# A change to a kernel

A Trainium2 kernel in raw Bass. Each change is traced through the code before it is run; then its result is given, and at the end why.

## The inputs

From the reference program:

~~~python
kernel_name = 'mk_adj_preln_d1_adj_256_b18c82'
_drawn_inputs = setup_inputs
def setup_inputs(seed: int = 0):
    np.random.seed(seed)
    _w = jnp.asarray
    def _rec_inputs():
        import jax
        import jax.numpy as jnp
        _gk = jax.random.key(seed)
        x = -0.000929 + 1 * jax.random.normal(jax.random.fold_in(_gk, 1), (8192, 256), jnp.float32)
        _w = (1.0 + jnp.arange(8192, dtype=jnp.float32)) ** -0.5
        _w = _w / _w.mean()
        _pij = jnp.clip(0.00195312 * _w[:, None] * _w[None, :], 0.0, 1.0)
        _a = jax.random.uniform(jax.random.fold_in(_gk, 2), (8192, 8192)) < _pij
        _a = jnp.logical_or(_a, jnp.eye(8192, dtype=bool))
        _af = _a.astype(jnp.float32)
        _af = _af * jax.random.uniform(jax.random.fold_in(_gk, 3), (8192, 8192), jnp.float32, 0.05, 1)
        adj = _af
        return x, adj
    x, adj = _rec_inputs()
    def _L0_gnn_setup():
        import jax, jax.numpy as jnp
        import numpy as np
        N = 4096
        IN = 256
        H = 8
        D = 32
        ALPHA = 0.2
        key = jax.random.key(seed)
        ks = jax.random.split(key, 9)
        xav = lambda k, sh: jax.random.normal(k, sh, jnp.float32) * np.float32(np.sqrt(2.0 / (sh[0] + sh[-1])))
        return {'x': jax.random.normal(ks[0], (N, IN), jnp.float32), 'adj_matrix': jax.random.uniform(ks[1], (N, N), jnp.float32), 'W': xav(ks[2], (H * D, IN)), 'We': xav(ks[3], (H, 1)), 'be': jnp.zeros((H,), jnp.float32), 'a_src': xav(ks[4], (H, D)), 'a_dst': xav(ks[5], (H, D)), 'Wr': xav(ks[6], (H * D, IN)), 'br': jnp.zeros((H * D,), jnp.float32)}
    _L0_gnn_all = _L0_gnn_setup()
    _L0_gnn_in = {k: v for k, v in _L0_gnn_all.items() if k in ('W', 'We', 'be', 'a_src', 'a_dst', 'Wr', 'br', )}
    del _L0_gnn_all
    return {
        "x": x,
        "adj": adj,
        "L0_gnn_W": _L0_gnn_in["W"],
        "L0_gnn_We": _L0_gnn_in["We"],
        "L0_gnn_be": _L0_gnn_in["be"],
        "L0_gnn_a_src": _L0_gnn_in["a_src"],
        "L0_gnn_a_dst": _L0_gnn_in["a_dst"],
        "L0_gnn_Wr": _L0_gnn_in["Wr"],
        "L0_gnn_br": _L0_gnn_in["br"],
    }
def setup_inputs(seed=0):
    import zlib
    import numpy as np
    out = dict(_drawn_inputs(seed))
    spreads = {'L0_gnn_be': (0.0, 2.0), 'L0_gnn_br': (0.0, 0.1)}
    factors = {'L0_gnn_We': 2.95, 'L0_gnn_a_src': 2.996}
    for name, (base, spread) in spreads.items():
        noise = np.random.default_rng([zlib.crc32(name.encode()), seed]).standard_normal(out[name].shape)
        drawn = base * np.exp(spread * noise) if base else spread * noise
        out[name] = jnp.asarray(drawn.astype(out[name].dtype))
    for name, factor in factors.items():
        out[name] = (out[name] * factor).astype(out[name].dtype)
    return out
~~~

## The kernel

This version passes the check below. Parts that the changes do not touch are left out, as marked.

~~~python
from contextlib import ExitStack
import numpy as np
import concourse.bass as bass
from concourse import mybir
ALU = mybir.AluOpType
ACT = mybir.ActivationFunctionType
F32 = mybir.dt.float32
U32 = mybir.dt.uint32
I32 = mybir.dt.int32
BF16 = mybir.dt.bfloat16
AX_X = mybir.AxisListType.X
P = 128
N = 8192
IN = 256
H = 8
D = 32
HD = H * D
TILES = N // P
UNITS = TILES // 2
ROW = HD + H
ALPHA = 0.2
EPS = 1e-5
NEG = -1e30
PAD = 8
JBITS = 17
LOW = (1 << JBITS) - 1
GSLOTS = 81
LANES = 4
PIECES = 8
PIECE = N // PIECES
FIRST = 1
HEAD = 9
GROUPS = ((4, (50, 32, 28, 24)),
          (8, (36, 26, 24, 22, 20, 18, 17, 15)),
          (16, (29, 20, 18, 16, 15, 14, 13, 11)),
          (24, (25, 17, 15, 14, 13, 12, 11, 9)),
# ... lines 37 to 47 stand in the diff
KMAX = 8 * (max(DIRECT) // 8 + 1)
VMAX = 8 * max(n for n, _ in SEGS.values())
WIDE = max(len(ks) * (HEAD + 2 * ks[0]) for _, ks in GROUPS)
RANKS = max(len(ks) * (ks[0] + 1) for _, ks in GROUPS)
OUTS = 4
LATE = 3
RES_FIRST = 13
GROUP = 8
HALF = N // 2
QUARTER = N // 4
STEPS = 4 * H
DST_BUFS = 3
TAIL = 51
SMALL_FROM = 50
SMALL = (GSLOTS * ROW - N // 2 - DST_BUFS * QUARTER - 4 * 512) // ROW
MASKED = -2.0 ** 100
PACE = 9.0
ASIDE_HEAD = 5
HOOKED = 6
class Source:
    def __init__(self, t, K, group, place):
        self.t, self.K, self.group, self.place = t, K, group, place
        self.segs, self.power = SEGS[max(a for a in SEGS if a <= t)]
        self.rounds = K // 8 + 1
# ... lines 72 to 78 stand in the diff
        n = self.K - self.act_slots
        cuts = [n * i // self.parts for i in range(self.parts + 1)]
        return list(zip(cuts[:-1], cuts[1:]))
    def slots(self, lo, hi):
        at, n = (self.ring + lo) % self.ring_slots, hi - lo
        first = min(n, self.ring_slots - at)
        return [(lo, at, first)] + ([(lo + first, 0, n - first)] if n > first else [])
    def slot(self, k):
        return self.slots(k, k + 1)[0][1]
class Group:
    def __init__(self, g, t0, ks):
        self.g, self.t0, self.ks, self.n, self.K = g, t0, ks, len(ks), ks[0]
        self.W, self.D = HEAD + 2 * ks[0], ks[0] + 1
        self.first = t0 - FIRST
        self.listed = t0 + self.n - FIRST
def plan():
    sources = [Source(FIRST + i, K, None, None) for i, K in enumerate(DIRECT)]
    units = [Unit(i, K, sources[i], None, None) for i, K in enumerate(DIRECT)]
    groups = []
    for g, (t0, ks) in enumerate(GROUPS):
        group = Group(g, t0, ks)
        groups.append(group)
        for i, K in enumerate(ks):
            sources.append(Source(t0 + i, group.K, group, i))
            units.append(Unit(len(units), K, None, group, i))
    found = [FOUND[u] if u < len(FOUND) else min(len(sources), u + LEAD) for u in range(len(units))]
    for group in groups:
        group.ranked_at = min(u for u in range(len(units)) if found[u] >= group.listed)
        group.placed_at = min(group.ranked_at + 1, group.first - 2)
        group.at_once = group.placed_at == group.ranked_at
        group.dealt_after = min(max(group.placed_at + 1, group.first - 3), group.first - 1)
        group.loaded_after = min(group.dealt_after + 1, group.first - 1)
    at, owner, part_sums, acts, issued = 0, [None] * GSLOTS, 0, 0, 0
    for un in units:
        if un.u == SMALL_FROM:
            at = 0
        un.ring = at
        un.free_at = [owner[un.slot(k)] for k in range(un.K)]
        un.parts_before, un.act_before = part_sums, acts
        for n, (lo, hi) in enumerate(un.dve_parts()):
            for k in range(lo, hi):
                owner[un.slot(k)] = ("part_sum", part_sums + n + 1)
        for k in range(un.K - un.act_slots, un.K):
            owner[un.slot(k)] = ("tile_sum", un.u + 1)
        part_sums += un.parts
        acts += un.act_slots
        at = (at + un.K) % un.ring_slots
        un.gather_seq = issued
        issued += un.K
        if un.u >= LATE:
            units[un.u - LATE].store_seq = issued
            issued += 1
        for group in groups:
            if group.dealt_after == un.u:
                group.deal_seq = issued
                issued += group.n
            if group.loaded_after == un.u:
                group.load_seq = issued
                issued += 1
    for un in units[-LATE:]:
        un.store_seq = issued
# ... lines 140 to 147 stand in the diff
def segments(n, power):
    bounds = [0]
    for s in range(1, n + 1):
        bounds.append(max(bounds[-1] + 8, int(round(N * (s / n) ** power))))
    return bounds
def gat_kernel(nc, x, adj, W, We, be, a_src, a_dst, Wr, br, out):
    table = nc.dram_tensor("table", (N + PAD, ROW), F32, kind="Internal").ap()
    resid = nc.dram_tensor("resid", (N, HD), F32, kind="Internal").ap()
    dst_rows = nc.dram_tensor("dst_rows", (H, N), F32, kind="Internal").ap()
    normed = nc.dram_tensor("normed", (UNITS, P, 2 * IN), F32, kind="Internal").ap()
    with ExitStack() as ctx:
        sources, units, groups, found, steps_taken = plan()
        lists = [nc.dram_tensor(f"lists{group.g}", (group.n * P, group.W), F32, kind="Internal").ap() for group in groups]
        def sb(name, shape, dt=F32):
            return ctx.enter_context(nc.sbuf_tensor(name, shape, dt))
        def sem(name):
            return ctx.enter_context(nc.semaphore(name))
        banks = ctx.enter_context(nc.psum_tensor("banks", [P, 8, 512], F32))
        ps_hnT = banks[:, 0:2, :].rearrange("p u (b n) -> p u b n", b=2)
        ps_hd = banks[:, 2:6, 0:ROW + H].rearrange("p (u b) n -> p u b n", u=2)
        ps_res = banks[:, 4:6, 0:HD]
        ps_dst = banks[:, 6, :]
        ps_w, ps_w2 = banks[:, 6, :], banks[:, 7, :]
        ps_sum = banks[:, 0:2, 0:HD]
        ps_pt = [banks[:, q, :] for q in (2, 3, 6, 7)]
# ... lines 173 to 179 stand in the diff
        eps = sb("eps", [P, 1])
        br_all = sb("br_all", [P, HD])
        be_all = sb("be_all", [P, H])
        we_all = sb("we_all", [P, H])
        seg_base = {(n, w): sb(f"seg_base{n}_{int(10 * w)}", [P, n * 8]) for n, w in sorted({(so.segs, so.power) for so in sources})}
        s_all = sb("s_all", [P, TILES, H])
        flags = sb("flags", [P, TILES])
        flagT = sb("flagT", [TILES, 1])
        flag_row = sb("flag_row", [1, TILES], I32)
        group_row = sb("group_row", [1, TILES // GROUP], I32)
        any_row = sb("any_row", [1, 1], I32)
        adj_sb = sb("adj_sb", [P, 2, N])
        arena = sb("arena", [P, max(GSLOTS * ROW + 4 * WIDE + 2 * IN, 3 * N)])
        gath = arena[:, 0:GSLOTS * ROW].rearrange("p (k r) -> p k r", r=ROW)
        stage, dealt = (arena[:, GSLOTS * ROW + i * 2 * WIDE:GSLOTS * ROW + (i + 1) * 2 * WIDE].rearrange(
            "p (b w) -> p b w", b=2) for i in range(2))
        work = sb("work", [P, max(5 * VMAX + 4 * KMAX, 2 * TILES * D)])
        val8, idx8, jpad, key_lo, key_hi = (work[:, i * VMAX:(i + 1) * VMAX] for i in range(5))
        idx8, jpad, key_lo, key_hi = (w.bitcast(U32) for w in (idx8, jpad, key_lo, key_hi))
        slot_lo, slot_hi = (work[:, 5 * VMAX + i * KMAX:5 * VMAX + (i + 1) * KMAX].bitcast(U32) for i in range(2))
        ahi = sb("ahi", [P, KMAX], U32)
        own = [sb(f"own{i}", [P, HEAD + 2 * K]) for i, K in enumerate(DIRECT)]
        ids = sb("ids", [P, TILES], U32)
        left = [5 * VMAX + 2 * KMAX]
        def spare(width):
            left[0] += width
            assert left[0] <= 2 * TILES * D
            return work[:, left[0] - width:left[0]]
        numbers = spare(KLIST + 1)
        limits = spare(len(GROUPS) * (KLIST + 1)).rearrange("p (g d) -> p g d", d=KLIST + 1)
        valid = spare(GMAX * KLIST)
        degree = sb("degree", [P, GMAX])
        same = spare(RANKS)
        above = spare(RANKS)
        above_sum = sb("above_sum", [P, KLIST + 1])
        excess = sb("excess", [P, KLIST + 1])
        over = sb("over", [P, 1])
        rank_f = sb("rank_f", [P, GMAX])
        rank = sb("rank", [P, 2, GMAX], U32)
        lower = sb("lower", [P, P])
        pre = sb("pre", [P, 2, KMAX * H])
        prob = sb("prob", [P, 2, KMAX * H])
        flag8 = sb("flag8", [P, 1])
        rmax = sb("rmax", [P, H])
        rsum = sb("rsum", [P, H])
        rinv = sb("rinv", [P, 2, H])
        out_sb = [w_all[:, c, 0:HD] for c in range(2)] + [spare(HD) for c in range(2)]
        out_sb += [w_all[:, c, 272:528] for c in range(2)]
        def sums_of(u):
            return out_sb[u % OUTS if u < TAIL or u % OUTS < 2 else 2 + u % OUTS]
        hx_two = sb("hx_two", [P, 2, 2 * IN])
        lists_end = GSLOTS * ROW + 4 * WIDE
        hx_sb = [hx_two[:, 0, :], hx_two[:, 1, :], arena[:, lists_end:lists_end + 2 * IN]]
        dealt_flat = dealt[:, :, :].rearrange("p b w -> p (b w)")
        sd_all = dealt_flat[:, 0:TILES * H].rearrange("p (t h) -> p t h", h=H)
        sd_turned = dealt_flat[:, TILES * H:TILES * H + 512]
        pad_row = prob[0:PAD, 0, 0:ROW]
        gflat = arena
        at = [0]
        def part(width):
            at[0] += width
            return gflat[:, at[0] - width:at[0]]
        w_sb = part(2 * IN).rearrange("p (q n) -> p q n", q=2)
        wr_sb = part(2 * IN).rearrange("p (q n) -> p q n", q=2)
        a_blk = part(32).rearrange("p (q n) -> p q n", q=2)
        x_sb = part(4 * 2 * IN).rearrange("p (u b n) -> p u b n", u=4, b=2)
        hn = part(2 * 2 * IN).rearrange("p (u b n) -> p u b n", u=2, b=2)
        hnT = part(4 * 2 * IN).rearrange("p (u b n) -> p u b n", u=4, b=2)
        hd_sb = part(2 * 2 * (ROW + H)).rearrange("p (u b n) -> p u b n", u=2, b=2)
        stat = part(4 * 12).rearrange("p (u b n) -> p u b n", u=4, b=2)
        mv = part(4 * 4).rearrange("p (u b n) -> p u b n", u=4, b=2)
        rstd = part(4 * 2).rearrange("p (u b) -> p u b", u=4)
        sdev = part(4 * 2).rearrange("p (u b) -> p u b", u=4)
        assert at[0] <= GSLOTS * ROW
        bias_m = gflat[:, 0:N]
        dst_bc = gflat[:, N:2 * N]
        u_sb = [adj_sb[:, 1, :], gflat[:, 2 * N:3 * N]]
        a_t = adj_sb[:, 0, :]
# ... lines 258 to 275 left out
        first_u = [arena[:, 0:N] if h in (ASIDE_HEAD, ASIDE_HEAD + 2) else adj_sb[:, 0, :] for h in range(H)]
        assert SMALL * ROW >= N
        def own_on_vector(h, r):
            return r % 2 == 1 or h >= ASIDE_HEAD
        def turned_before(h):
            if h == ASIDE_HEAD:
                return None
            return h - 2 if h > ASIDE_HEAD else h - 1
# ... lines 284 to 287 left out
        S = {n: sem(n) for n in (
# ... lines 289 to 300 left out
            "weighted", "part_sum", "tile_sum", "evac",
# ... lines 302 to 345 left out
        def _(sp):
# ... lines 347 to 389 left out
            for i in range(STEPS):
# ... lines 391 to 419 left out
        def _(pool):
# ... lines 421 to 491 left out
            def store(un):
                pool.wait_ge(S["evac"], un.u + 1)
# ... lines 494 to 511 left out
            def load_dealt(group):
# ... lines 513 to 515 left out
                if group.g >= 2:
                    before = groups[group.g - 2]
                    landed(pool, units[before.first + before.n - 1].store_seq + 1)
# ... lines 519 to 522 left out
            for un in units:
                gather(un)
                if un.u >= LATE:
                    store(units[un.u - LATE])
# ... lines 527 to 531 left out
            for un in units[-LATE:]:
                store(un)
            landed(pool, units[-1].store_seq + 1)
            pool.sem_inc(S["d_free"], 1)
        @block.vector
        def _(dve):
# ... lines 538 to 740 left out
            def evacuate(un):
                u = un.u
                dve.wait_ge(S["tile_sum"], u + 1)
                dve.wait_ge(S["recip"], u + 1)
                if u >= OUTS:
                    landed(dve, units[u - OUTS].store_seq + 1)
                v.tensor_tensor(sums_of(u).rearrange("p (h d) -> p h d", d=D),
                                ps_sum[:, u % 2, :].rearrange("p (h d) -> p h d", d=D),
                                rinv[:, u % 2, :].unsqueeze(2).to_broadcast([P, H, D]), ALU.mult).then_inc(S["evac"], 1)
            def first_scores(i):
# ... lines 751 to 761 left out
                if own_on_vector(h, r):
                    before = turned_before(h)
                    if before is None:
                        dve.wait_ge(S["tile_sum"], len(units))
# ... lines 766 to 773 left out
                v.tensor_tensor_reduce(u, u, w, 1.0, -3e38, ALU.add, ALU.max, first_max[:, r:r + 1]).then_inc(S["t_u"], 1)
                dve.wait_ge(S["t_u"], i + 1)
                if r == 3:
                    v.tensor_reduce(first_top[:, b:b + 1], first_max, AX_X, ALU.max).then_inc(S["t_m1"], 1)
                    dve.wait_ge(S["t_m1"], h + 1)
                    v.scalar_tensor_tensor(out=first_leak[:, b:b + 1], in0=first_top[:, b:b + 1], scalar=ALPHA,
                                           in1=first_top[:, b:b + 1], op0=ALU.mult, op1=ALU.max).then_inc(S["t_m2"], 1)
                    dve.wait_ge(S["t_m2"], h + 1)
                    v.tensor_scalar(first_nmax[:, b:b + 1], first_leak[:, b:b + 1], -1.0, None, ALU.mult
                                    ).then_inc(S["t_m"], 1)
                v.scalar_tensor_tensor(out=u, in0=u, scalar=ALPHA, in1=u, op0=ALU.mult, op1=ALU.max
                                       ).then_inc(S["t_leak"], 1)
            def first_finish(h):
                b = h % 2
                dve.wait_ge(S["t_exp"], 4 * h + 4)
                v.tensor_reduce(first_den[:, b:b + 1], first_sum[:, b, :], AX_X, ALU.add).then_inc(S["t_sum"], 1)
                dve.wait_ge(S["t_sum"], h + 1)
                v.reciprocal(first_rec[:, b:b + 1], first_den[:, b:b + 1]).then_inc(S["t_rec"], 1)
                if h == 0:
                    dve.wait_ge(S["t_res"], 16)
                dve.wait_ge(S["t_rec"], h + 1)
                dve.wait_ge(S["t_oT"], h + 1)
                v.scalar_tensor_tensor(out=first_out[:, h * D:(h + 1) * D], in0=ps_out[:, b, :],
                                       scalar=first_rec[:, b:b + 1], in1=first_res[:, h * D:(h + 1) * D],
                                       op0=ALU.mult, op1=ALU.add).then_inc(S["t_fin"], 1)
            def first_step(i):
                if i < STEPS:
                    first_scores(i)
                if i % 4 == 1 and i >= 9:
                    first_finish(i // 4 - 2)
            def flag_columns():
                dve.wait_ge(S["fl_t"], 1)
                v.tensor_reduce(flagT[:, :], ps_flag[0:TILES, 0:P], AX_X, ALU.max).then_inc(S["fl_max"], 1)
            def flag_rows():
                dve.wait_ge(S["fl_row"], 1)
                v.tensor_scalar(flag_row[:, :], ps_flag_row[0:1, 0:TILES], 0.0, None, ALU.is_gt).then_inc(S["fl_ready"], 1)
                dve.wait_ge(S["fl_ready"], 1)
                v.tensor_reduce(group_row[:, :], flag_row[:, :].rearrange("p (g r) -> p g r", r=GROUP), AX_X, ALU.max
                                ).then_inc(S["gr_ready"], 1)
                dve.wait_ge(S["gr_ready"], 1)
                v.tensor_reduce(any_row[:, :], group_row[:, :], AX_X, ALU.max).then_inc(S["any_ready"], 1)
            done_finds = 1
            for un in units[:TAIL]:
                at_once = [group for group in groups if group.at_once and group.ranked_at == un.u]
                while done_finds < found[un.u] - (not at_once):
                    find(done_finds)
                    for m in range(2 * sources[done_finds].rounds):
                        sort_step(done_finds, m)
                    decode(done_finds)
                    done_finds += 1
                for group in at_once:
                    count(group)
                c = done_finds if done_finds < found[un.u] else None
                steps = 0 if c is None else 2 * sources[c].rounds
                if c is not None:
                    find(c)
                for m in range(max(steps, 4)):
                    if m < steps:
                        sort_step(c, m)
                    if m < 4:
                        softmax_step(un, m)
                if c is not None:
                    decode(c)
                    done_finds += 1
                if un.u:
                    evacuate(units[un.u - 1])
                for group in groups:
                    if group.placed_at == un.u:
                        place(group)
                for m in range(4, 7):
                    softmax_step(un, m)
                weight(un)
                for group in groups:
                    if group.ranked_at == un.u and not group.at_once:
                        count(group)
            for un in units[TAIL:]:
                for m in range(4):
                    softmax_step(un, m)
# ... lines 852 to 864 stand in the diff
            evacuate(units[-1])
            for i in range(steps_taken, STEPS + 4):
                first_step(i)
            first_finish(H - 1)
            done = dve.alloc_register("dense_dve")
            dve.reg_mov(done, 0)
            def dense_tile(dve, t):
                    n = dve.snap(done)
                    dve.wait_ge(S["d_adj"], n * 16 + 16)
                    v.tensor_scalar(bias_m, a_t, 0.0, NEG, ALU.is_le, ALU.mult).then_inc(S["d_mask"], 1)
                    hold(dve, S["d_mask"], n + 1)
                    def scores(g, h, b):
                        u = [u_sb[b][:, r * HALF:(r + 1) * HALF] for r in range(2)]
                        def leak(r):
                            v.scalar_tensor_tensor(out=u[r], in0=u[r], scalar=ALPHA, in1=u[r],
                                                   op0=ALU.mult, op1=ALU.max).then_inc(S["d_leak"], 1)
                        hold(dve, S["d_pv"], g + 1)
                        v.tensor_scalar(u[0], a_t[:, 0:HALF], we_all[:, bass.ds(h, 1)],
                                        s_all[:, bass.ds(t, 1), bass.ds(h, 1)].rearrange("p a h -> p (a h)"),
                                        ALU.mult, ALU.add).then_inc(S["d_own"], 1)
                        for r in range(2):
                            dve.wait_ge(S[f"d_dst{r}"], n * (16 * H) + (h * 16 + 16))
                            w = dst_bc[:, r * HALF:(r + 1) * HALF]
                            v.tensor_tensor(w, w, bias_m[:, r * HALF:(r + 1) * HALF], ALU.add).then_inc(S["d_w"], 1)
                        for r in range(2):
                            hold(dve, S["d_src"] if r else S["d_own"], g + 1)
                            hold(dve, S["d_w"], g * 2 + (r + 1))
                            v.tensor_tensor_reduce(u[r], u[r], dst_bc[:, r * HALF:(r + 1) * HALF], 1.0, -3e38,
                                                   ALU.add, ALU.max, umax[:, r:r + 1]).then_inc(S["d_u1"], 1)
                        dve.wait_ge(S["d_u1"], g * 2 + 3)
                        leak(0)
                        dve.wait_ge(S["d_u1"], g * 2 + 4)
                        v.tensor_tensor(ushift[:, b:b + 1], umax[:, 0:1], umax[:, 1:2], ALU.max).then_inc(S["d_m1"], 1)
                        dve.wait_ge(S["d_m1"], g + 1)
                        v.scalar_tensor_tensor(out=uleak[:, b:b + 1], in0=ushift[:, b:b + 1], scalar=ALPHA,
                                               in1=ushift[:, b:b + 1], op0=ALU.mult, op1=ALU.max
                                               ).then_inc(S["d_m2"], 1)
                        dve.wait_ge(S["d_m2"], g + 1)
                        v.tensor_scalar(nmax[:, b:b + 1], uleak[:, b:b + 1], -1.0, None, ALU.mult
                                        ).then_inc(S["d_m"], 1)
                        leak(1)
                    def finish(g, h, b):
                        dve.wait_ge(S["d_exp"], g * 2 + 2)
                        v.tensor_tensor(uden[:, b:b + 1], uden2[:, b, 0:1], uden2[:, b, 1:2], ALU.add
                                        ).then_inc(S["d_sum"], 1)
                        dve.wait_ge(S["d_sum"], g + 1)
                        v.reciprocal(urec[:, b:b + 1], uden[:, b:b + 1]).then_inc(S["d_rec"], 1)
                        dve.wait_ge(S["d_rec"], g + 1)
                        dve.wait_ge(S["d_oT"], g + 1)
                        v.scalar_tensor_tensor(out=dout[:, bass.ts(h, D)], in0=ps_out[:, b, :],
                                               scalar=urec[:, b:b + 1], in1=dres[:, bass.ts(h, D)],
                                               op0=ALU.mult, op1=ALU.add).then_inc(S["d_fin"], 1)
                    hold(dve, S["d_res"], n * 16 + 16)
                    G = n * H
                    scores(G, 0, 0)
                    with dve.Fori(0, H // 2 - 1) as hp:
                        h = hp * 2
                        scores(G + h + 1, h + 1, 1)
                        finish(G + h, h, 0)
                        scores(G + h + 2, h + 2, 0)
                        finish(G + h + 1, h + 1, 1)
                    scores(G + 7, 7, 1)
                    finish(G + 6, 6, 0)
                    finish(G + 7, 7, 1)
                    dve.reg_add(done, done, 1)
            flagged_tiles(dve, dense_tile)
        @block.scalar
        def _(act):
            s = nc.scalar
            act.wait_ge(S["eps_set"], 1)
            def deviation(u, q):
                act.wait_ge(S["mv_done"], u + 1)
                s.activation(sdev[:, q, :], mv[:, q, :, 1], ACT.Sqrt, bias=eps[:, :]).then_inc(S["sd_done"], 1)
            def relu(u, q):
                act.wait_ge(S["hnT_ps"], u + 1)
                if not isinstance(u, int) or u >= 4:
                    act.wait_ge(S[f"normed_out{q}"], (u // 4 if isinstance(u, int) else u >> 2) * 16)
                s.activation(hnT[:, q, :, :], ps_hnT[:, q % 2, :, :], ACT.Relu).then_inc(S["hnT_done"], 1)
            def copies(u, q):
                act.wait_ge(S["proj_done"], u + 1)
                if not isinstance(u, int) or u >= 2:
                    half = u // 2 if isinstance(u, int) else u >> 1
                    act.wait_ge(S[f"hd_out{q % 2}"], half * 16)
                    act.wait_ge(S["s_done"], u - 1)
# ... lines 949 to 981 left out
            def exps(un):
                u, K, b = un.u, un.K, un.u % 2
                act.wait_ge(S["z_ready"], u + 1)
                if u >= 2:
                    act.wait_ge(S["act_weighted"], units[u - 1].act_before)
                s.activation(prob[:, b, 0:K * H], pre[:, b, 0:K * H], ACT.Exp).then_inc(S["exped"], 1)
                act.wait_ge(S["exped"], u + 1)
                for k in range(K - un.act_slots, K):
# ... lines 990 to 1032 left out
            def first_step(i):
                h, r = divmod(i, 4)
                if h:
                    if r == 0:
                        first_exp(h - 1, 0)
                    if r < 3:
                        first_exp(h - 1, r + 1)
                    if r == 0 and h >= 2:
                        first_sums_out(h - 2)
                    for q in range(4 * r, 4 * r + 4):
                        seen = (h - 1) * 16 + q + 1
                        act.wait_ge(S["t_tr"], seen)
                        if seen > 4:
                            act.wait_ge(S["t_used"], seen - 4)
                        s.activation(first_pt[q % 4], ps_pt[q % 4], ACT.Copy).then_inc(S["t_ev"], 1)
                if h < H and r == (1 if h else 3):
                    if h == 0:
                        landed(act, units[TAIL - 1].store_seq + 1)
                        act.wait_ge(S["over_c"], len(groups))
                        act.wait_ge(S["flag_b"], TILES - FIRST)
                        for b in range(2):
                            act.wait_ge(S[f"hd_out{b}"], 16 * (UNITS // 2))
                    if h >= 2:
                        act.wait_ge(S["t_used"], (h - 1) * 16)
                    act.dma_start(h_sb[h % 2][:, :].rearrange("p (c d) -> p c d", d=D),
                                  table[PAD:PAD + N, h * D:(h + 1) * D].rearrange("(c p) d -> p c d", p=P)
                                  ).then_inc(S[f"t_h{h % 2}"], 16)
                if h < H and not own_on_vector(h, r):
                    if i == 0:
                        act.wait_ge(S["t_adj"], 16)
                        act.wait_ge(S["scanned"], segs_before[-1] + sources[-1].segs)
                    cols = slice(r * QUARTER, (r + 1) * QUARTER)
                    s.activation(first_u[h][:, cols], first_a[:, cols], ACT.Identity, scale=we_all[:, h:h + 1],
                                 bias=s_all[:, 0, h:h + 1]).then_inc(S["t_own"], 1)
            prepare(units[0])
            for un in units:
                late = un.u + 1 < len(units) and (un.steps or units[un.u + 1].place == 0)
                if un.u + 1 < len(units) and not late:
                    prepare(units[un.u + 1])
                for i in un.steps:
                    first_step(i)
                exps(un)
                if late:
                    prepare(units[un.u + 1])
                if un.u and RES_FIRST + un.u - 1 < TILES:
                    residual(RES_FIRST + un.u - 1)
            for i in range(steps_taken, STEPS + 4):
                first_step(i)
# ... lines 1081 to 1133 left out
        def _(pe):
# ... lines 1135 to 1186 left out
            def tile_sums(un):
                u, K = un.u, un.K
                if u >= 2:
                    pe.wait_ge(S["evac"], u - 1)
                for n, (lo, hi) in enumerate(un.dve_parts()):
                    pe.wait_ge(S["weighted"], un.parts_before + n + 1)
                    for k in range(lo, hi):
                        last = m.matmul(ps_sum[:, u % 2, :], ident[:, :], gath[:, un.slot(k), 0:HD],
                                        start=(k == 0), stop=(k == K - 1))
                    last.then_inc(S["part_sum"], 1)
                if not un.act_slots:
                    pe.wait_ge(S["part_sum"], un.parts_before + un.parts)
                    pe.sem_inc(S["tile_sum"], 1)
                    return
                for n in range(un.act_slots):
                    k = K - un.act_slots + n
                    pe.wait_ge(S["act_weighted"], un.act_before + n + 1)
                    last = m.matmul(ps_sum[:, u % 2, :], ident[:, :], gath[:, un.slot(k), 0:HD],
                                    start=False, stop=(k == K - 1))
                last.then_inc(S["tile_sum"], 1)
            def ranks(group):
                n, D = group.n, group.D
                rv = ps_rank[:, 0:n * D].rearrange("p (n d) -> p n d", n=n)
                if group.g == 0:
                    pe.wait_ge(S["lower_set"], 1)
                pe.wait_ge(S["above_summed"], group.g + 1)
                m.matmul(ps_above[:, 0:D], ones[:, :], above_sum[:, 0:D], start=True, stop=True)
                m.matmul(rv, lower[:, :], same[:, 0:n * D], start=True, stop=False)
                m.matmul(rv, ones[:, :], above_sum[:, 0:D].unsqueeze(1).to_broadcast([P, n, D]), start=False, stop=False)
                for j in range(1, n):
                    m.matmul(rv[:, j:n, :], ones[:, :], same[:, 0:(n - j) * D], start=False, stop=(j == n - 1))
                m.matmul(ps_above[:, 0:D], ones[:, :], above_sum[:, 0:D], start=True, stop=True
                         ).then_inc(S["rank_ps"], 1)
            pe.wait_ge(S["s_done"], UNITS)
            for q in range(4):
                last = m.transpose(ps_dst[:, q * P:(q + 1) * P],
                                   sd_all[:, q * 16:(q + 1) * 16, :].rearrange("p t h -> p (t h)"), ident[:, :])
            last.then_inc(S["dst_ps"], 1)
            for t in range(RES_FIRST):
                residual(t)
            def first_step(i):
                h, r = i // 4 - 1, i % 4
                if h < 0:
                    return
                hv = h_sb[h % 2][:, :].rearrange("p (c d) -> p c d", d=D)
                def turn_back(g):
                    pe.wait_ge(S["t_ot"], g + 1)
                    m.transpose(ps_out[:, g % 2, :], ot_sb[:, g % 2, :], ident[0:D, 0:D]).then_inc(S["t_oT"], 1)
                def weighted(q):
                    if q == 0:
                        pe.wait_ge(S[f"t_h{h % 2}"], 16 * (h // 2 + 1))
                    pe.wait_ge(S["t_ev"], h * 16 + q + 1)
                    for j in range(4):
                        last = m.matmul(ps_acc[:, h % 2, :], hv[:, 4 * q + j, :], first_pt[q % 4][:, j * P:(j + 1) * P],
                                        start=(q == 0 and j == 0), stop=(q == 15 and j == 3))
                    last.then_inc(S["t_used"], 1)
                pe.wait_ge(S["t_exp"], 4 * h + r + 1)
                for q in range(4 * r, 4 * r + 4):
                    for j in range(4):
                        last = m.transpose(ps_pt[q % 4][:, j * P:(j + 1) * P],
                                           first_u[h][:, (4 * q + j) * P:(4 * q + j + 1) * P], ident[:, :])
                    last.then_inc(S["t_tr"], 1)
                    if q == 1 and h:
                        turn_back(h - 1)
                    if q >= 2:
                        weighted(q - 2)
                if r == 3:
                    weighted(14)
                    weighted(15)
                    if h == H - 1:
                        turn_back(h)
            for un in units:
                for group in groups:
                    if group.at_once and group.ranked_at == un.u:
                        ranks(group)
                ahead = units[un.u + 1].steps if un.u >= TAIL and un.u + 1 < len(units) else []
                if un.u == TAIL:
                    for i in un.steps:
                        first_step(i)
                for i in ahead:
                    first_step(i)
                tile_sums(un)
                if RES_FIRST + un.u < TILES:
                    residual(RES_FIRST + un.u)
                for group in groups:
                    if group.ranked_at == un.u and not group.at_once:
                        ranks(group)
                if un.u == TAIL:
                    pe.wait_ge(S["over_c"], len(groups))
                    pe.wait_ge(S["flag_b"], TILES - FIRST)
                    m.transpose(ps_flag[0:TILES, 0:P], flags[:, :], ident[:, :]).then_inc(S["fl_t"], 1)
                if un.u == TAIL + 1:
                    pe.wait_ge(S["fl_max"], 1)
                    m.matmul(ps_flag_row[0:1, 0:TILES], flagT[:, :], ident[0:TILES, 0:TILES], start=True, stop=True
                             ).then_inc(S["fl_row"], 1)
            for i in range(steps_taken, STEPS + 4):
                first_step(i)
            pe.sem_inc(S["d_pv"], 2)
            pe.sem_inc(S["d_used"], 4)
            done = pe.alloc_register("dense_pe")
            pe.reg_mov(done, 0)
            def dense_tile(pe, t):
                    n = pe.snap(done)
                    def turn_back(g, b):
                        hold(pe, S["d_ot"], g + 1)
                        m.transpose(ps_out[:, b, :], ot_sb[:, b, :], ident[0:D, 0:D]).then_inc(S["d_oT"], 1)
                    def head(h, b, landed, first=False):
                        g = n * H + h
                        pe.wait_ge(S[f"d_h{b}"], n * (16 * H // 2) + landed)
                        hv = h_sb[b][:, :].rearrange("p (c d) -> p c d", d=D)
                        def weighted(q):
                            pe.wait_ge(S["d_ev"], g * 16 + (q + 1))
                            for r in range(4):
                                last = m.matmul(ps_acc[:, b, :], hv[:, 4 * q + r, :],
                                                pt_sb[q % 4][:, r * P:(r + 1) * P], start=(q == 0 and r == 0),
                                                stop=(q == 15 and r == 3))
                            return last.then_inc(S["d_used"], 1)
                        for q in range(16):
                            if q % 8 == 0:
                                pe.wait_ge(S["d_exp"], g * 2 + (q // 8 + 1))
                            for r in range(4):
                                last = m.transpose(ps_pt[q % 4][:, r * P:(r + 1) * P],
                                                   u_sb[b][:, (4 * q + r) * P:(4 * q + r + 1) * P], ident[:, :])
                            last.then_inc(S["d_tr"], 1)
                            if q == 1 and not first:
                                turn_back(g - 1, 1 - b)
                            if q >= 2:
                                weighted(q - 2)
                        weighted(14)
                        weighted(15)
                        pe.wait_ge(S["d_used"], (g + 1) * 16 + 4)
                        pe.sem_inc(S["d_pv"], 1)
                        pe.sem_inc(S["d_acc"], 1)
                    head(0, 0, 16, first=True)
                    with pe.Fori(0, H // 2 - 1) as hp:
                        head(hp * 2 + 1, 1, hp * 16 + 16)
                        head(hp * 2 + 2, 0, hp * 16 + 32)
                    head(H - 1, 1, 16 * H // 2)
                    turn_back(n * H + (H - 1), 1)
                    pe.reg_add(done, done, 1)
            flagged_tiles(pe, dense_tile)
_INS = ["x", "adj", "L0_gnn_W", "L0_gnn_We", "L0_gnn_be", "L0_gnn_a_src", "L0_gnn_a_dst", "L0_gnn_Wr", "L0_gnn_br"]
_OUTS = [((N, HD), "float32")]
def kernel(**inputs):
    import numpy as _np
    import concourse.bacc as _bacc
    from concourse import mybir as _mybir
    from concourse.bass_utils import run_bass_kernel_spmd as _run
    nc = _bacc.Bacc("TRN2", target_bir_lowering=False, num_devices=1)
    arrays, args = {}, []
    for name in _INS:
        a = _np.ascontiguousarray(inputs[name])
        arrays[f"in_{name}_dram"] = a
        args.append(nc.dram_tensor(f"in_{name}_dram", a.shape, _mybir.dt.from_np(a.dtype), kind="ExternalInput").ap())
    for i, (shape, dtype) in enumerate(_OUTS):
        dt = _mybir.dt.from_np(_np.dtype(dtype))
        args.append(nc.dram_tensor(f"out_{i}_dram", shape, dt, kind="ExternalOutput").ap())
    gat_kernel(nc, *args)
    r = _run(nc, [arrays], core_ids=[0])
    got = tuple(r.results[0][f"out_{i}_dram"] for i in range(len(_OUTS)))
    return got[0]
~~~

## The check

Each version is built for the chip and then run in the instruction-level simulator with its race detector on. The run must end, and the outputs must be finite and agree with the reference within bounds. A version can fail by a data race, a semaphore race, a deadlock, NaN or inf, wrong values, a read of memory that it has not written, or a refusal by the build. The simulator fills memory that was never written with NaN and refuses most reads of bytes that still belong to an earlier tile.

## Change 1, to the kernel above

~~~diff
--- before.py
+++ after.py
@@ -37,11 +37,12 @@
           (32, (22, 15, 14, 13, 12, 11, 10, 8)),
           (40, (23, 15, 13, 12, 10, 9, 8, 7)),
           (48, (23, 13, 12, 11, 10, 9, 8, 7)),
-          (56, (20, 13, 11, 10, 9, 8, 7, 6)))
+          (56, (20, 11, 9, 8)),
+          (60, (18, 11, 9, 7)))
 DIRECT = (75, 61, 58)
 SEGS = {1: (35, 2.3), 2: (26, 2.0), 3: (19, 2.0), 4: (17, 1.9), 8: (14, 2.1), 14: (12, 1.8), 16: (9, 2.0), 24: (9, 2.1), 32: (7, 2.0),
         48: (7, 1.6)}
-FOUND = (5, 7, 10, 12, 15, 16, 18, 20, 21, 22)
+FOUND = (5, 8, 11, 14, 16, 17, 18, 20, 21, 22)
 LEAD = 13
 GMAX = max(len(ks) for _, ks in GROUPS)
 KLIST = max(ks[0] for _, ks in GROUPS)
@@ -72,7 +73,7 @@
 class Unit:
     def __init__(self, u, K, source, group, place):
         self.u, self.K, self.source, self.group, self.place = u, K, source, group, place
-        self.act_slots = 0 if u >= TAIL else K // 2 if K < 18 else 10 if K < 20 or K > 38 else 14 if K < 32 else 16
+        self.act_slots = K // 3 if u >= TAIL else K // 2 if K < 18 else 10 if K < 20 or K > 38 else 14 if K < 32 else 16
         self.ring_slots = SMALL if u >= SMALL_FROM else GSLOTS
         self.parts = 2 if K < 30 else 3 if K < 40 else 8
     def dve_parts(self):
@@ -140,8 +141,8 @@
         issued += 1
     passed, taken = 0.0, 0
     for un in units:
-        passed += 1.35 * (un.K + 1) if un.u >= TAIL else 0.0
-        un.steps = range(taken, min(STEPS, int(passed / PACE)))
+        passed += (1.35 * (un.K + 1) if un.u >= TAIL else 0.0) + (2 * PACE if un.u == TAIL else 0.0)
+        un.steps = range(taken, min(4 * ASIDE_HEAD, int(passed / PACE)))
         taken = max(taken, un.steps.stop)
     assert taken <= 4 * ASIDE_HEAD
     return sources, units, groups, found, taken
@@ -173,7 +174,7 @@
         ps_acc = banks[0:D, 4:6, 0:P]
         ps_out = banks[:, 4:6, 256:256 + D]
         ps_rank, ps_above = banks[:, 2, :], banks[:, 3, :]
-        ps_flag, ps_flag_row = banks[:, 4, 384:512], banks[:, 5, 384:512]
+        ps_flag, ps_flag_row = banks[:, TAIL % 2, 384:512], banks[:, 1 - TAIL % 2, 384:512]
         ident = sb("ident", [P, P])
         ones = sb("ones", [P, P])
         w_all = sb("w_all", [P, 2, 528])
@@ -852,13 +853,13 @@
                 for group in groups:
                     if group.placed_at == un.u:
                         place(group)
+                for i in un.steps:
+                    first_step(i)
+                evacuate(units[un.u - 1])
                 if un.u == TAIL + 1:
                     flag_columns()
                 if un.u == TAIL + 2:
                     flag_rows()
-                for i in un.steps:
-                    first_step(i)
-                evacuate(units[un.u - 1])
                 for m in range(4, 7):
                     softmax_step(un, m)
                 weight(un)
~~~

### Trace

1. Hunks in order.
   - GROUPS: the last group (56, eight entries) becomes (56, (20,11,9,8)) and (60, (18,11,9,7)). FOUND is slightly delayed. This touches `lists`, `limits`, `dealt`, `stage`, and the rank, deal and load positions.
   - `act_slots` becomes `K // 3` for `u >= TAIL`, where it was 0. This touches `act_weighted`, `part_sum` and `tile_sum`.
   - Steps: `2 * PACE` is credited at TAIL, and the cap becomes `4 * ASIDE_HEAD` = 20.
   - `ps_flag` moves from bank 4 to bank `TAIL % 2` = 1. `ps_flag_row` moves from bank 5 to bank 0. Columns stay 384:512.
   - Vector tail loop: `first_step` and `evacuate(un.u - 1)` now precede `flag_columns` and `flag_rows`.

2. Counts. Units are 3 + 4 + 6·8 + 4 + 4 = 63 = TILES − FIRST, so `flag_b` still targets 63. `over_c` targets `len(groups)`, now 9; its increments are left out. Nine rows of `limits` take 9·51 = 459 columns. `left` runs 1560, 1611, 2070, 2470 (`valid` 400), 2766, 3062, then 3574 after two HD buffers, below 4096 on the printed calls.

3. New group positions. For u ≥ 10, `found` = u + 13, capped at 63. Group 7 (first = 55, listed = 59) is ranked at 46, placed at 47, dealt after 52, loaded after 53. Group 8 (first = 59, listed = 63) is ranked at 50, placed at 51, dealt after 56, loaded after 57. The count at 50 is inside `units[:TAIL]`, and the placement at 51 is in the tail loop. Does loading group 8 overwrite rows of group 6 still in use? `landed(pool, units[before.first + before.n - 1].store_seq + 1)` names unit 54. Its store is issued at un = 57 and waits for `evac` 55, which follows that unit's softmax. The reuse closes there.

4. Ring. SMALL = (21384 − 4096 − 6144 − 2048) // 264 = 34. Unit 50 takes slots 0–10, 51 takes 11–20, 52 takes 21–29, 53 takes 30–33 and 0–3, 54 takes 4–10, 55 takes 11–30, 56 takes 31–33 and 0–7, 57 takes 8–16, 58 takes 17–24, 59 takes 25–33 and 0–8. The youngest owner needed by gather 55 is 53; by gather 59 it is 57; by gather 62 it is 59. All are at least two units back, so no gather needs its immediate predecessor's sum.

5. Act slots in the tail. Unit 51 (K = 10) gives 3 and the Vector engine 7; unit 62 (K = 7) gives 2 and 5. `tile_sums` takes the second branch, waits for `act_before + n + 1`, and increments `tile_sum` on its last matmul. `k == 0` is always a Vector part, so `start` is set once. One increment per unit remains. The counts agree.

6. Steps. Unit 51: 1.35·11 + 18 = 32.85, giving steps 0–2. Unit 52: 46.35, steps 3 and 4. Unit 53: 58.5, step 5. Unit 55: 97.65, steps 7–9. The total is 205.65, which would be 22 and is capped at 20. The assertion holds.

7. Is there a cycle at TAIL? The PE runs `ahead` = steps 3 and 4 before `tile_sums(51)`. Step 4 waits for `t_exp` 1, which the Scalar engine makes in its step 4 at unit 52 from the Vector engine's step 3 there. Were `flag_columns` still first in unit 52, it would wait for `fl_t` behind that PE step, and a cycle would result. The moved lines put the steps first, so it opens. The Scalar engine's step 3 waits for store 50, issued after gather 53; that gather's slots 0–3 belong to unit 50, already summed. The Vector engine's step 4 needs `t_own`, made after PE step 4 transposes quarter 0; that needs no tile sum of 51. No cycle shows in the printed lines.

8. Why the flags left banks 4 and 5: `ps_acc` occupies those banks, and PE step 4 already calls `weighted(0)` into bank 4 before the flag transpose. A `start` there would clear written-bits of an open group, as the Trainium skill's page "PSUM — Partial Sum Buffer" states. The move cures that. In bank 1, `tile_sums(51)` has closed its group, so its sums stay intact.

9. Who else touches bank 1 at that time? `ps_sum = banks[:, 0:2, 0:HD]`, and 51 % 2 = 1. On the PE: `tile_sums(51)` increments `tile_sum` to 52, then come the waits for `over_c` and `flag_b`, then `m.transpose(ps_flag[0:TILES, 0:P], ...)` writes bank 1, partitions 0–63. On the Vector engine in unit 52: `evacuate(51)` waits for `tile_sum` 52, `recip` 52 and store 47, then reads `ps_sum[:, 1, :]`, bank 1, partitions 0–127. Does any wait put one after the other? The PE does not wait for `evac` 52 there. The Vector engine meets `fl_t` only in `flag_columns`, which now stands after `evacuate`. Before the diff that wait came first. The producers of `over_c` and `flag_b` are left out; finding ends at unit 50, and nothing printed ties them to `evac` 52. The columns are disjoint (0:256 against 384:512), but the same skill page says a PE write and a Vector read on one bank and quadrant collide even at disjoint columns.

10. The second pair. After `tile_sums(52)` into bank 0 the PE waits for `fl_max` 1, which the Vector engine makes in unit 52 before `weight(52)`, so it is already met. The matmul into `ps_flag_row`, bank 0, partition 0, follows at once. In unit 53 the Vector engine runs step 5, then `evacuate(52)`, which waits for `tile_sum` 53 and reads bank 0, before `flag_rows` waits for `fl_row`. Again no order. The timing is close too: PE step 5 runs before `tile_sums(52)` and its `weighted(4)` needs `t_ev` from the Scalar engine's step 5 in unit 53, so the Vector engine may stand at `evacuate(52)` when the sum ends, and both engines are released together.

11. Would the opposite parity matter? Bank 0 at unit 51 held sums of unit 50, evacuated before `weight(51)`, which `tile_sums(51)` waits for. The chosen parity is exactly the bank whose evacuation is outstanding.

12. Later reads: `flag_columns` reads bank 1 before `weight(52)`, and the next bank-1 sums (unit 53) need later weights. `flag_rows` reads bank 0 before `weight(53)`, and unit 54's sums come later. Those close.

13. Weighing: counts, ring, dealt reuse and waits hold in the printed lines. Two pairs of PE write and Vector read share a PSUM bank and quadrant with no ordering wait. The first is the flag transpose against `evacuate(51)`, the second the flag-row matmul against `evacuate(52)`. The forecast is a race on a PSUM bank; the remaining doubt is that the bytes are disjoint.

Verdict before the run: it fails with a data race (chance of passing: 34 in 100).

### Result

The version failed with a data race.

~~~text
PsumBankConflict: PSUM bank conflict (core 0): DVE READ(banks) and the earlier PE WRITE(banks) both use PSUM bank 1, partitions 0-31, and nothing orders them: the earlier instruction is PE instruction #1669 and engine DVE is only synchronized with PE instructions through #1668.
Prior Instruction I-25300 :  PE Matmult wait:S[flag_b]>=63 out=[dt.float32@banks_set+896:[[4096, 64], [1, 128]]] in=[dt.float32@ident_set:[[128, 128], [1, 128]], dt.float32@flags_set:[[64, 128], [1, 64]]] start_tensor_calc=True stop_tensor_calc=True is_transpose=True tile_size=(128, 64) tile_position=(0, 0)  update:S[fl_t]++1
Current Instruction I-15364 : DVE TensorTensor wait:S[landed3]>=4496 out=[dt.float32@w_all_set+800:[[1056, 128], [1, 256]]] in=[dt.float32@banks_set+512:[[4096, 128], [1, 256]], dt.float32@rinv_set+8:[[16, 128], [1, 8], [0, 32]]] op=AluOpType.mult  update:S[evac]++1
~~~

## Trying a fix

Step 9 found this: PE #1669, waiting for `flag_b` 63, is the flag transpose, and the DVE TensorTensor updating `evac` is `evacuate(51)`, both in bank 1. Exchanging the parity gives each flag write the bank already evacuated, which also cures step 10's pair.

~~~diff
--- before.py
+++ after.py
@@ -175,5 +175,5 @@
         ps_out = banks[:, 4:6, 256:256 + D]
         ps_rank, ps_above = banks[:, 2, :], banks[:, 3, :]
-        ps_flag, ps_flag_row = banks[:, TAIL % 2, 384:512], banks[:, 1 - TAIL % 2, 384:512]
+        ps_flag, ps_flag_row = banks[:, 1 - TAIL % 2, 384:512], banks[:, TAIL % 2, 384:512]
         ident = sb("ident", [P, P])
         ones = sb("ones", [P, P])
~~~

The transpose enters bank 0 after `evacuate(50)`, through the `weighted` wait of unit 51; the row matmul enters bank 1 after `evacuate(51)`, through that of unit 52. Both flag reads precede the weights that release their bank's next sums. No wait, count or space is added, so no new cycle arises. The doubt is another fault in left-out lines that the first race hid. Chance of passing: 77 in 100.

The patched version passed the check.

The run confirms that the exchange clears the reported pair and that no further fault shows in the check; the patched version was not run on a chip. Step 10's pair was never reported, so that it was a fault too rests on reading. The patch cures the fault with waits already present, adds no order and gives up no part of the change. Waits on the PE for `evac` 52 and 53 before the two flag writes would be another place to mend.

## Why change 1 failed

The deciding rule is that two engines need an order per PSUM bank and quadrant, whatever the columns. Before the change, the flag tile stood in bank 4, away from `ps_sum`.

The fault would show on a chip when the two overlap in time. The Trainium skill's page "PSUM — Partial Sum Buffer" says that such a TensorE write and VectorE read raise `PSUM_COLLISION` and corrupt the read.

The trace in hindsight. The forecast was right, and step 9 decided it. Step 1 is false where it says that FOUND is delayed: five of its entries rise, so finding runs earlier. Groups 0 to 2 are still ranked at units 1, 4 and 10, so nothing later in the trace rests on it. Recounted and holding: 3574 columns in step 2, the ring in step 4, 205.65 in step 6, and the parity in step 11, on which the repair rests. The result settles the doubt of step 13: disjoint bytes do not excuse a shared bank. Steps 2 and 9 leaned on left-out producers of `over_c` and `flag_b`; the message confirms that they give no order here. The second pair, in step 10, was not reported. The patched version lacks it, because its row matmul writes bank 1, whose `evacuate(51)` comes before `weight(52)`, and `tile_sums(52)` has waited for that weight.

To carry over. When a PSUM scratch tile moves into a bank that another engine still evacuates, look for waits that order the write and that evacuation one way or the other, directly or through another semaphore, as `weighted` does in the patch. Disjoint columns do not help, and moving the reader's wait on the write behind the evacuation takes away the order that this wait gave.
